# A change to a kernel

A Trainium2 kernel in raw Bass. Each change is traced through the code before it is run; then its result is given, and at the end why.

## The inputs

From the reference program:

~~~python
kernel_name = 'mk_flamingo_gated_d1_seqx_r4_a3a7af'
~~~

The reference program's inputs, by name, type and shape:

~~~text
x: float32 [16, 256, 256]
ctx_1024: float32 [16, 256, 256]
g_xattn: float32 [1]
g_ffn: float32 [1]
L0_xattn_wq: float32 [256, 256]
L0_xattn_wk: float32 [256, 256]
L0_xattn_wv: float32 [256, 256]
L0_ffn_Wg: float32 [8, 256]
L0_ffn_W1: float32 [8, 704, 256]
L0_ffn_W2: float32 [8, 704, 256]
L0_ffn_W3: float32 [8, 256, 704]
~~~

## The kernel

This version passes the check below. Parts that the changes do not touch are left out, as marked.

~~~python
from contextlib import ExitStack
import numpy as np
import concourse.bass as bass
from concourse import mybir
ALU = mybir.AluOpType
ACT = mybir.ActivationFunctionType
F32 = mybir.dt.float32
BF16 = mybir.dt.bfloat16
F16 = mybir.dt.float16
I32 = mybir.dt.int32
U32 = mybir.dt.uint32
AX_X = mybir.AxisListType.X
P = 128
EPS = 1e-5
TOP_K = 2
ONE = 1 << 23
XN_EXP = 11
def gated_cross_attention_and_experts(nc, x, ctxT, g_xattn, g_ffn, wqT, wkT, wv, WgT, W1T, W2T, W3T, out):
    B, S, D = x.shape
    E = WgT.shape[1]
    H = W3T.shape[0]
    T = B * S
    KD = D // P
    KT = S // P
    NT = T // P
    KF = H // P
    HL = H - KF * P
    KH = KF + 1
    KM = 2 * KF + 1
    HM = KF * P
    HB = H // 2
    HEAD = 31
    ROW = D + 16
    W_AT, ID_AT = D, D + E
    RING = 8
    REGION = T + P
    MOE_TILES = (TOP_K * T + E * (P - 1)) // P
    BANK = 512
    ARENA = 6656
    COUNTED = B - 6
    ROWS = 4
    EARLY = 16
    LATE = MOE_TILES - EARLY
    PEELED = 12
# ... lines 45 to 48 left out
    PARTS = [(0, 0), (1, 0), (0, 1)]
    CONSTS = 2
    UNROLL = 8
# ... lines 52 to 58 left out
    xs = nc.dram_tensor("rows_by_expert", (E * REGION, ROW), F32, kind="Internal").ap()
    with ExitStack() as ctx:
        def sb(name, shape, dt=F32):
            return ctx.enter_context(nc.sbuf_tensor(name, shape, dt))
        def sem(name):
            return ctx.enter_context(nc.semaphore(name))
        psum = ctx.enter_context(nc.psum_tensor("psum", [P, 8, BANK], F32))
        bank = [psum[:, i, :] for i in range(8)]
        arena = ctx.enter_context(nc.sbuf_tensor("arena", [P, ARENA], F32))
        def carve(at, shape, rows=P):
            n = int(np.prod(shape))
            assert at + n <= ARENA
            names = " ".join("abcd"[:len(shape)])
            flat = arena[0:rows, at:at + n]
            if len(shape) == 1:
                return flat
            return flat.rearrange(f"p ({names}) -> p {names}", **dict(zip("abcd", shape)))
        w1 = [sb(f"w1_{n}", [P, KD, E * H], F16) for n in ("hi", "lo")]
        w2 = [sb(f"w2_{n}", [P, KD, E * H], F16) for n in ("hi", "lo")]
        w3 = [sb(f"w3_{n}", [P, KH, E * D], F16) for n in ("hi", "lo")]
        wg = [sb(f"wg_{n}", [P, KD, E], F16) for n in ("hi", "lo")]
        w12_in = sb("w12_in", [P, 2, KD, H])
        w3_in = sb("w3_in", [P, KH, D])
        ssq = sb("ssq", [P, 2])
        rt_ssq = sb("rt_ssq", [P, 1])
        rt_scale = sb("rt_scale", [P, 1], I32)
        rt_unscale = sb("rt_unscale", [P, 1], I32)
        rt_half = sb("rt_half", [P, 1], I32)
        halves = sb("halves", [P, 3, E], I32)
        w_scale = sb("w_scale", [P, 2], I32)
        w_unscale = sb("w_unscale", [P, 3, E], I32)
        wq_t = carve(5120, [KD, D])
        wk_t = carve(5632, [KD, D])
        wv_s = sb("wv_s", [P, KD, D])
        wg_s = sb("wg_s", [P, KD, E])
        qk = sb("qk", [P, KD, D])
        ident = sb("ident", [P, P])
        ident16 = sb("ident16", [P, P], F16)
        ones_f = sb("ones_f", [P, P])
        before = sb("before", [P, P], BF16)
        ones = sb("ones", [P, P], BF16)
# ... lines 100 to 106 left out
        gates = sb("gates", [P, 2])
        tanh_g = sb("tanh_g", [P, 2])
        silu_first = sb("silu_first", [P, 2])
        xa = sb("xa", [P, RING * KT, D])
        xn2r = sb("xn2r", [P, ROWS, KT, ROW])
        xn2f = carve(0, [KT, D])
# ... lines 113 to 115 left out
        mv2 = sb("mv2", [P, 2, KT, 2])
        var_eps = sb("var_eps", [P, 2, 2 * KT])
        rstd = sb("rstd", [P, 2, 2 * KT])
        shift = sb("shift", [P, 2, KT])
        wq_mean = sb("wq_mean", [P, KD])
        x_t = carve(3072, [KD, S])
        z_s = carve(3584, [KD, S])
# ... lines 123 to 126 left out
        sums = sb("sums", [P, 2, KT])
        rsum = sb("rsum", [P, KT])
        probs_t = carve(5632, [KT, S])
        xn2_t = carve(6144, [512]).bitcast(F16).rearrange("p (h c s) -> p h c s", h=2, c=KD)
        top8 = sb("top8", [P, KT, 8])
        idx8 = sb("idx8", [P, KT, 8], U32)
        hot = sb("hot", [P, KT, TOP_K, E])
        mask = sb("mask", [P, KT, E], BF16)
# ... lines 135 to 174 left out
        s_w = sem("s_w")
        s_gate = sem("s_gate")
        s_tanh = sem("s_tanh")
# ... lines 178 to 186 left out
        s_hi3 = sem("s_hi3")
        s_lo12 = sem("s_lo12")
        s_lo3 = sem("s_lo3")
        s_wg = sem("s_wg")
        s_rt_sq = sem("s_rt_sq")
        s_rt_ssq = sem("s_rt_ssq")
        s_rt_half = sem("s_rt_half")
        s_rt_scale = sem("s_rt_scale")
        s_pool = sem("s_pool")
        s_x2st = [sem(f"s_x2st{k}") for k in range(2)]
        s_xf = sem("s_xf")
        s_xh = sem("s_xh")
        s_shift = sem("s_shift")
        s_dummy = sem("s_dummy")
        s_x = [sem(f"s_x_{k}") for k in range(RING)]
        s_ctx = [sem(f"s_ctx{k}") for k in range(2)]
# ... lines 203 to 207 left out
        s_rstd = sem("s_rstd")
        s_xn2 = sem("s_xn2")
# ... lines 210 to 223 left out
        s_x2 = sem("s_x2")
        s_t2 = sem("s_t2")
        s_t2_copied = sem("s_t2_copied")
        s_rt = sem("s_rt")
        s_rcopy = sem("s_rcopy")
# ... lines 229 to 262 left out
        sc_ps = bank[3].rearrange("p (t s) -> p t s", t=KT)
        pt_ps = bank[4].rearrange("p (t s) -> p t s", t=KT)
        o_ps = bank[5].rearrange("p (t d) -> p t d", t=KT)
        t2_ps = bank[6].bitcast(F16).rearrange("p (h c s) -> p h c s", h=2, c=KD)
        rt_ps = bank[7][:, 0:KT * E]
        rank_ps = bank[7][:, 64:64 + KT * E]
        cnt_ps = bank[7][:, 128:128 + E]
        ssq_ps = bank[7][:, 192:194]
        rt_ssq_ps = bank[6][:, 0:1]
        g_ps = psum[:, 0:2, 0:HB]
        u_ps = psum[:, 2:4, 0:HB]
        y_ps = [bank[4 + k][:, 0:D] for k in range(2)]
        def at_least(eng, s, v):
            if not (isinstance(v, int) and v <= 0):
                eng.wait_ge(s, v)
# ... lines 278 to 284 left out
        def x_at(m):
            return KT * (m % RING)
        def live(m):
            return 0 <= m < B
# ... lines 289 to 370 left out
            def moe_step(i, j, k4, u, on):
                k = k4 % 2
                if on(i + 2):
                    wait_alone(sp, s_u, i + 1)
                    at = sp.value_load(row_i[0:1, bass.ds(i + 2, 1)], min_val=0, max_val=E * REGION - P)
                    rows = xs[bass.ds(at, P), 0:D].bitcast(F16)
                    sp.dma_start_transpose(xg_t[:, k].rearrange("p h c s -> p (h c) s"), rows).then_inc(s_xgt[k], 16)
                    wait_alone(sp, s_id, i + 1)
                    sp.dma_start(meta[:, k, :], xs[bass.ds(at, P), D:ROW]).then_inc(s_row[k], 16)
                if on(i):
                    wait_alone(sp, s_lo, i + 1)
                    wait_alone(sp, s_y, i - 1)
                    sp.dma_start_transpose(hid_t[k], hid_p[k]).then_inc(s_ht[k], 16)
                if isinstance(i, int) and PEELED - E // 2 <= i < PEELED:
                    for half in range(2):
                        pad(2 * (i - (PEELED - E // 2)) + half)
# ... lines 387 to 390 left out
        def _(pool):
# ... lines 392 to 406 left out
            pool.memset(done[:], 0.0)
            pool.memset(xn2r[:], 0.0)
            pool.wait_ge(s_pool, 5)
            pool.tensor_copy(ident16[:], ident[:])
            pool.iota(token[:], [[P, NT]], base=0, channel_multiplier=1)
            pool.iota(iota_e[:], [[1, E]], base=0, channel_multiplier=0, allow_small_or_imprecise_dtypes=True)
            pool.iota(region_of[:], [[REGION, E]], base=0, channel_multiplier=0, allow_small_or_imprecise_dtypes=True)
            pool.iota(iota_i[:], [[1, MOE_TILES]], base=0, channel_multiplier=0,
                      allow_small_or_imprecise_dtypes=True).then_inc(s_const, CONSTS)
            def deviations(n):
                k = n % 2
# ... lines 418 to 420 left out
                if live(n + 1):
                    pool.wait_ge(s_mv1, n + 2)
                at_least(pool, s_exp, min(n, B))
                if live(n - 2):
                    ins = pool.tensor_scalar(var_eps[:, k, 0:KT], mv2[:, k, :, 1], EPS, 2.0 ** (-2 * XN_EXP), ALU.add, ALU.mult)
                if live(n + 1):
                    ins = pool.tensor_scalar(var_eps[:, k, KT:2 * KT], mv1[:, 1 - k, :, 1], EPS, None, ALU.add)
                ins.then_inc(s_ve, 1)
                pool.wait_ge(s_ve, n + 2)
                pool.tensor_tensor(rstd[:, k, a:b], var_eps[:, k, a:b], neg_half[:, a:b], ALU.pow).then_inc(s_rstd, 1)
            def scatter(m):
                k = m % 2
                pool.wait_ge(s_slot, m + 1)
                for t in range(KT):
                    for c in range(TOP_K):
                        col = t * TOP_K + c
                        pool.indirect_dma_start(
                            out=xs[:, :], out_offset=bass.IndirectOffsetOnAxis(ap=slot_i[:, k, col:col + 1], axis=0),
                            in_=xn2r[:, m % ROWS, t, :], in_offset=None).then_inc(s_scat[k], 16)
            def low_rows(m):
                r = m % ROWS
                pool.wait_ge(s_xf, m + 1)
                pool.wait_ge(s_xh, m + 1)
                pool.tensor_tensor(xn2r[:, r, :, D // 2:D].bitcast(F16), xn2f,
                                   xn2r[:, r, :, 0:D // 2].bitcast(F16), ALU.subtract).then_inc(s_xn2, 1)
            for n in range(-1, B + 2):
                deviations(n)
                if live(n - 5):
                    scatter(n - 5)
                if live(n - 2):
                    low_rows(n - 2)
            scatter(B - 3)
            for k in range(2):
                pool.wait_ge(s_x2st[k], 16 * (B // 2))
            pool.wait_ge(s_dummy, 16)
# ... lines 456 to 476 left out
        def _(act):
            act.wait_ge(s_qk, 1)
            act.activation(qk[:], z_ps, ACT.Copy).then_inc(s_qk_copied, 1)
            def router_weights(n):
                if isinstance(n, int) and n == 0:
                    act.wait_ge(s_gate, 32)
                    act.activation(tanh_g[:], gates[:], ACT.Tanh).then_inc(s_tanh, 1)
                    act.wait_ge(s_w, 32)
                    act.activation(wg[0][:].bitcast(BF16), wg_s[:], ACT.Square, accum_out=rt_ssq[:]).then_inc(s_rt_sq, 1)
                    act.wait_ge(s_tanh, 1)
                if isinstance(n, int) and n == 1:
                    act.wait_ge(s_rt_scale, 1)
                    act.activation(wg[0][:], wg_s[:], ACT.Copy, scale=rt_scale[:].bitcast(F32)).then_inc(s_wg, 1)
            def copy_probs(m):
                act.wait_ge(s_pt, m + 1)
                act.activation(probs_t, pt_ps, ACT.Copy).then_inc(s_pt_copied, 1)
            def norm_rows(m):
                act.wait_ge(s_shift, m + 1)
                at_least(act, s_xn2, m)
                for t in range(KT):
                    ins = act.activation(xn2f[:, t, :], xa[:, x_at(m) + t, :], ACT.Identity,
                                         scale=rstd[:, m % 2, t:t + 1], bias=shift[:, m % 2, t:t + 1])
                ins.then_inc(s_xf, 1)
            def copy_rows(m):
                act.wait_ge(s_t2, m + 1)
                act.activation(xn2_t, t2_ps, ACT.Copy).then_inc(s_t2_copied, 1)
            def store_rows(m):
                act.wait_ge(s_x2, m + 1)
                at_least(act, s_x2st[m % 2], 16 * (m // 2))
                act.dma_start(out_v[m], xa[:, x_at(m):x_at(m) + KT, :]).then_inc(s_x2st[m % 2], 16)
            def exponents(m):
                k = m % 2
# ... lines 509 to 523 left out
                ins.then_inc(s_sq, 1)
            for n in range(-1, B):
                k, e = n % 2, n // 2
                router_weights(n)
                if live(n):
                    act.wait_ge(s_z, n + 1)
                    act.activation(z_s, z_ps, ACT.Copy).then_inc(s_z_copied, 1)
                    act.wait_ge(s_v, n + 1)
                    act.activation(v_s[:, k], v_ps, ACT.Copy, scale=tanh_g[:, 0:1]).then_inc(s_v_copied, 1)
                if live(n - 3):
                    copy_rows(n - 3)
                if live(n - 1):
                    copy_probs(n - 1)
                if live(n - 2):
                    norm_rows(n - 2)
                    store_rows(n - 2)
                if live(n):
                    act.wait_ge(s_scale, n + 1)
                    act.activation((w1, w2)[k][0][:, :, e * H:(e + 1) * H], w12_in[:, k], ACT.Copy,
                                   scale=w_scale[:, 0:1].bitcast(F32)).then_inc(s_hi12, 1)
                    exponents(n)
                if n == B - 1:
# ... lines 546 to 556 left out
            def gate(i, u):
                act.wait_ge(s_g, i + 1)
                at_least(act, s_hmul, i)
                act.activation(act_g, g_ps, ACT.Silu, scale=w_unscale[:, 0, bass.ds(expert[u], 1)].bitcast(F32)).then_inc(s_silu, 1)
            def high(i, j, k):
                act.wait_ge(s_hmul, i + 1)
                if not (isinstance(i, int) and i < 2):
                    act.wait_ge(s_ht[k], 16 * j)
                act.activation(hid_p[k][:, 0:H], hid.rearrange("p b h -> p (b h)"), ACT.Copy).then_inc(s_hi, 1)
            def moe_step(i, j, k4, u, on):
                k = k4 % 2
                at = i if isinstance(i, int) else None
                if at == 3:
                    copy_rows(B - 1)
                if on(i):
                    gate(i, u)
                    if at == 0:
                        copy_probs(B - 1)
                        copy_rows(B - 3)
                    if at == 1:
                        copy_rows(B - 2)
                    high(i, j, k)
                    if at == 0 or at == 1:
                        norm_rows(B - 2 + i)
                        store_rows(B - 2 + i)
                if on(i - 2):
                    act.wait_ge(s_y, i - 1)
                    act.wait_ge(s_wsum, i - 1)
                    if not (isinstance(i, int) and i < 4):
                        act.wait_ge(s_add[k], 16 * (j - 1))
                    w4 = (k4 + 2) % 4
                    act.activation(y_s[:, k, :], y_ps[k], ACT.Copy, scale=wsum[:, w4:w4 + 1]).then_inc(s_y_copied, 1)
            act.wait_ge(s_unit, 1)
            act.wait_ge(s_map, 1)
            over_moe_tiles(act, moe_step, lambda i, n: take_experts(act, held, expert, i, n), lambda: act.wait_ge(s_map, 2))
        @block.tensor
        def _(pe):
# ... lines 594 to 601 left out
            def turn(dst, src, rows, cols, ident=ident):
                for c in range(cols):
                    for t in range(rows):
                        ins = pe.transpose(dst[:, c, t * P:(t + 1) * P], src[:, t, c * P:(c + 1) * P], ident[:])
                return ins
            def product(dst, left, right):
                for t in range(2):
                    for c in range(2):
                        ins = pe.matmul(dst[:, t, :], left[:, c, t * P:(t + 1) * P], right[:, c, :],
                                        start=(c == 0), stop=(c == 1))
                return ins
            def turn_probs(m):
                pe.wait_ge(s_exp, m + 1)
                at_least(pe, s_pt_copied, m)
                turn(pt_ps, probs, KT, KT).then_inc(s_pt, 1)
            def rank(m):
                pe.wait_ge(s_rcopy, m + 1)
                pe.wait_ge(s_seen1, m + 1)
                pe.matmul(rank_ps, before[:], mask[:].rearrange("p t e -> p (t e)"), start=True, stop=False)
                pe.matmul(rank_ps, ones[:], seen[:, m % 2].rearrange("p t e -> p (t e)"),
                          start=False, stop=True).then_inc(s_rank, 1)
            def values(m):
                pe.wait_ge(s_pt_copied, m + 1)
                pe.wait_ge(s_v_copied, m + 1)
                at_least(pe, s_x2, m)
                product(o_ps, probs_t, v_s[:, m % 2]).then_inc(s_pv, 1)
            def turn_rows(m):
                pe.wait_ge(s_xn2, m + 1)
                at_least(pe, s_t2_copied, m)
                for h in range(2):
                    ins = turn(t2_ps[:, h], xn2r[:, m % ROWS, :, h * D // 2:(h + 1) * D // 2].bitcast(F16), KT, KD, ident16)
                ins.then_inc(s_t2, 1)
            def router(m):
                pe.wait_ge(s_t2_copied, m + 1)
                at_least(pe, s_rcopy, m)
                at_least(pe, s_place, m - 1)
                pe.wait_ge(s_wg, 2)
                for t in range(KT):
                    for q, (a, b) in enumerate(PARTS):
                        for c in range(KD):
                            ins = pe.matmul(rt_ps[:, t * E:(t + 1) * E], xn2_t[:, a, c, t * P:(t + 1) * P], wg[b][:, c, :],
                                            start=(q == 0 and c == 0), stop=(q == 2 and c == KD - 1))
                ins.then_inc(s_rt, 1)
            def count(m):
                pe.wait_ge(s_seen, m)
                pe.matmul(cnt_ps, ones[:], seen[:, m % 2, 0, :], start=True, stop=True).then_inc(s_cnt, 1)
            def weight_sum(u):
                pe.wait_ge(s_sq, u + 1)
                at_least(pe, s_half, u)
                w = 1 + u % 2
                pe.matmul(ssq_ps[:, 0:w], ones_f[:], ssq[:, 0:w], start=True, stop=True).then_inc(s_ssq, 1)
            for n in range(-1, B):
                k = n % 2
                if live(n):
# ... lines 656 to 661 left out
                    if n == 0:
                        pe.wait_ge(s_w, 32)
                    product(v_ps, ctx_s[:, k], wv_s).then_inc(s_v, 1)
                if n == 0:
                    pe.wait_ge(s_rt_sq, 1)
                    pe.matmul(rt_ssq_ps, ones_f[:], rt_ssq[:], start=True, stop=True).then_inc(s_rt_ssq, 1)
                if live(n - 3):
                    turn_rows(n - 3)
                if live(n - 1):
                    turn_probs(n - 1)
                if live(n):
                    pe.wait_ge(s_z_copied, n + 1)
                    pe.wait_ge(s_t1_copied, n + 1)
                    product(sc_ps, x_t, z_s).then_inc(s_sc, 1)
                if live(n - 3):
                    router(n - 3)
                if n == COUNTED + 4:
                    count(COUNTED)
                if live(n - 4):
                    rank(n - 4)
                if live(n):
                    weight_sum(n)
                if live(n - 1):
                    values(n - 1)
                if live(n + 1):
                    m = n + 1
                    pe.wait_ge(s_x[m % RING], 16 * (m // RING) + 16)
                    at_least(pe, s_t1_copied, m)
                    turn(t1_ps, xa[:, x_at(m):x_at(m) + KT, :], KT, KD).then_inc(s_t1, 1)
            pe.wait_ge(s_lo12, 2 * E)
            pe.wait_ge(s_map, 1)
            def to_hidden(ps, w, e, k):
                for b in range(2):
                    for q, (x_part, w_part) in enumerate(PARTS):
                        for c in range(KD):
                            ins = pe.matmul(ps[:, b, :], xg_t[:, k, x_part, c, :], w[w_part][:, c, bass.ds(e * H + b * HB, HB)],
                                            start=(q == 0 and c == 0), stop=(q == 2 and c == KD - 1))
                return ins
# ... lines 700 to 709 left out
            def moe_step(i, j, k4, u, on):
                k = k4 % 2
                at = i if isinstance(i, int) else None
                if on(i):
                    pe.wait_ge(s_xgt[k], 16 * j + 16)
                    at_least(pe, s_silu, i)
                    if at == 0:
                        pe.wait_ge(s_t1_copied, B)
                    to_hidden(g_ps, w1, expert[u], k).then_inc(s_g, 1)
                    if at == 0:
                        turn_probs(B - 1)
                        turn_rows(B - 3)
                        pe.wait_ge(s_v_copied, B)
                    if at == 2 or at == 3:
                        router(B - 4 + i)
                        rank(B - 5 + i)
                    if at == 4:
                        rank(B - 1)
                        count(B)
                    at_least(pe, s_hmul, i)
                    to_hidden(u_ps, w2, expert[u], k).then_inc(s_u, 1)
                    if at == 0:
                        router(B - 3)
                        rank(B - 4)
                        values(B - 1)
                    if at == 1:
                        turn_rows(B - 2)
                if on(i - 2):
                    if at == 2:
                        pe.wait_ge(s_lo3, E)
                    pe.wait_ge(s_ht[k], 16 * j)
                    at_least(pe, s_y_copied, i - 3)
                    if at == 3:
                        pe.wait_ge(s_x2, B)
                    parts = [(c, 0, c) for c in range(KH)] + [(c, 1, c) for c in range(KH)] + [(KH + c, 0, c) for c in range(KF)]
                    for q, (c, w_part, r) in enumerate(parts):
                        ins = pe.matmul(y_ps[k], hid_t[k][:, c, :], w3[w_part][:, r, bass.ds(expert[u - 2] * D, D)],
                                        start=(q == 0), stop=(q == len(parts) - 1))
                    ins.then_inc(s_y, 1)
                    if at == 2:
                        turn_rows(B - 1)
            over_moe_tiles(pe, moe_step, take, lambda: pe.wait_ge(s_map, 2))
        @block.vector
        def _(dve):
            dve.wait_ge(s_const, CONSTS)
            def scales(half_exp, ssq_at, scale_at, s_h, s_s, n):
                dve.tensor_scalar(half_exp, ssq_at.bitcast(I32), 24, None, ALU.logical_shift_right).then_inc(s_h, 1)
                dve.wait_ge(s_h, n + 1)
                dve.tensor_scalar(scale_at, half_exp, -float(ONE), 203.0 * ONE, ALU.mult, ALU.add).then_inc(s_s, 1)
            def unscale(dst, half_exp, less):
                return dve.tensor_scalar(dst, half_exp, float(ONE), float((51 - less) * ONE), ALU.mult, ALU.add)
            def router_weights(n):
                if isinstance(n, int) and n == 0:
                    dve.wait_ge(s_rt_ssq, 1)
                    scales(rt_half[:], rt_ssq_ps, rt_scale[:], s_rt_half, s_rt_scale, 0)
                    unscale(rt_unscale[:], rt_half[:], XN_EXP)
                if isinstance(n, int) and n == 1:
                    dve.wait_ge(s_rt_scale, 1)
                    dve.wait_ge(s_wg, 1)
                    dve.scalar_tensor_tensor(out=wg[1][:], in0=wg_s[:], scalar=rt_scale[:].bitcast(F32), in1=wg[0][:],
                                             op0=ALU.mult, op1=ALU.subtract).then_inc(s_wg, 1)
            def lo12(u):
                e, k = u // 2, u % 2
                w = (w1, w2)[k]
                dve.wait_ge(s_hi12, u + 1)
                for c in range(KD):
                    ins = dve.scalar_tensor_tensor(out=w[1][:, c, e * H:(e + 1) * H], in0=w12_in[:, k, c],
                                                   scalar=w_scale[:, 0:1].bitcast(F32), in1=w[0][:, c, e * H:(e + 1) * H],
                                                   op0=ALU.mult, op1=ALU.subtract)
                ins.then_inc(s_lo12, 1)
            def lo3(e):
                dve.wait_ge(s_hi3, e + 1)
                dve.scalar_tensor_tensor(out=w3[1][:, :, e * D:(e + 1) * D], in0=w3_in[:], scalar=w_scale[:, 1:2].bitcast(F32),
                                         in1=w3[0][:, :, e * D:(e + 1) * D], op0=ALU.mult, op1=ALU.subtract).then_inc(s_lo3, 1)
# ... lines 784 to 804 left out
            def high_rows(m):
                k = m % 2
                dve.wait_ge(s_rstd, m + 4)
                dve.scalar_tensor_tensor(out=shift[:, k, :], in0=mv2[:, k, :, 0], scalar=-1.0, in1=rstd[:, k, 0:KT],
                                         op0=ALU.mult, op1=ALU.mult).then_inc(s_shift, 1)
                if m >= ROWS:
                    dve.wait_ge(s_scat[k], 16 * KT * TOP_K * (m // 2 - 1))
                for t in range(KT):
                    ins = dve.tensor_scalar(xn2r[:, m % ROWS, t, 0:D // 2].bitcast(F16), xa[:, x_at(m) + t, :], mv2[:, k, t, 0:1],
                                            rstd[:, k, t:t + 1], ALU.subtract, ALU.mult)
                ins.then_inc(s_xh, 1)
            def slots(m):
                k = m % 2
                dve.wait_ge(s_rank, m + 1)
                dve.tensor_tensor(place[:], rank_ps.rearrange("p (t e) -> p t e", t=KT),
                                  region_of[:].unsqueeze(1).to_broadcast([P, KT, E]), ALU.add).then_inc(s_place, 1)
                dve.wait_ge(s_place, m + 1)
                for c in range(TOP_K):
                    ins = dve.tensor_tensor(placed[:, :, c, :], hot[:, :, c, :], place[:], ALU.mult)
                ins.then_inc(s_placed, 1)
                dve.wait_ge(s_placed, m + 1)
                at_least(dve, s_scat[k], 16 * KT * TOP_K * (m // 2))
                with nc.allow_low_precision(reason="whole numbers below 2 ** 24"):
                    dve.tensor_reduce(slot_i[:, k, :], placed[:].rearrange("p t c e -> p (t c) e"), AX_X,
                                      ALU.add).then_inc(s_slot, 1)
# ... lines 830 to 854 left out
            def choose(m):
# ... lines 856 to 870 left out
                at_least(dve, s_rank, m)
                dve.tensor_tensor(mask[:], hot[:, :, 0, :], hot[:, :, 1, :], ALU.add).then_inc(s_mask, 1)
                dve.wait_ge(s_mask, m + 1)
                at_least(dve, s_seen, m)
                dve.tensor_tensor(seen[:, k, 1, :], seen[:, k, 0, :], mask[:, 0, :], ALU.add).then_inc(s_seen1, 1)
                dve.scalar_tensor_tensor(out=xn2r[:, m % ROWS, :, W_AT:W_AT + E], in0=rt_ps.rearrange("p (t e) -> p t e", t=KT),
                                         scalar=rt_unscale[:].bitcast(F32), in1=mask[:], op0=ALU.mult, op1=ALU.mult).then_inc(s_rcopy, 1)
                dve.wait_ge(s_seen1, m + 1)
                dve.tensor_tensor(seen[:, 1 - k, 0, :], seen[:, k, 1, :], mask[:, 1, :], ALU.add).then_inc(s_seen, 1)
            def units():
                dve.wait_ge(s_half, B)
                dve.wait_ge(s_tanh, 1)
                unscale(w_unscale[:, 0:2, :], halves[:, 0:2, :], XN_EXP)
                unscale(w_unscale[:, 2, :], halves[:, 2, :], 0)
                dve.tensor_scalar(h_unit[:, 0, :], halves[:, 0, :], -float(ONE), float((203 - HEAD) * ONE), ALU.mult, ALU.add)
                link(dve.tensor_scalar(h_unit[:, 1, :], halves[:, 0, :], float(ONE), float((51 + HEAD) * ONE), ALU.mult, ALU.add))
                link(dve.tensor_tensor(unscale_y[:], w_unscale[:, 1, :].bitcast(F32), w_unscale[:, 2, :].bitcast(F32), ALU.mult))
                dve.scalar_tensor_tensor(out=unscale_y[:], in0=unscale_y[:], scalar=tanh_g[:, 1:2], in1=h_unit[:, 1, :].bitcast(F32),
                                         op0=ALU.mult, op1=ALU.mult).then_inc(s_unit, 1)
            plan = [0]
            def link(ins):
                plan[0] += 1
                ins.then_inc(s_plan, 1)
                dve.wait_ge(s_plan, plan[0])
# ... lines 895 to 928 left out
            def other_tiles():
# ... lines 930 to 933 left out
                link(dve.scalar_tensor_tensor(out=tile_row[1], in0=tile_row[1], scalar=done[:, 0:1], in1=iota_i[0:1, 0:LATE],
                                              op0=ALU.add, op1=ALU.add))
                dve.tensor_scalar(row_i[:, EARLY:MOE_TILES], tile_row[1], float(P), pad_f[:, E - 1:E], ALU.mult, ALU.min).then_inc(s_map, 1)
            centre()
            for n in range(-2, B):
                k, e = n % 2, n // 2
                router_weights(n)
                if live(n - 4):
                    choose(n - 4)
                if live(n + 2):
                    first_moments(n + 2)
                if live(n - 2):
                    high_rows(n - 2)
                if live(n):
                    dve.wait_ge(s_ssq, n + 1)
                if n == COUNTED + 4:
                    dve.wait_ge(s_cnt, 1)
                    dve.tensor_scalar(cnt_i[:], cnt_ps[0:1], 0.0, None, ALU.add).then_inc(s_plan, 1)
                if live(n - 4):
                    slots(n - 4)
                if live(n):
                    half_exp = halves[:, k:1 + 2 * k, e]
                    scales(half_exp, ssq_ps[:, 0:1 + k], w_scale[:, 0:1 + k], s_half, s_scale, n)
                    maxima(n)
                if n == COUNTED + 4:
                    full_tiles()
                if n == B - 1:
                    lo12(n)
# ... lines 962 to 966 left out
                        lo3(e)
            units()
            lo3(E - 1)
            choose(B - 4)
            held = [dve.alloc_register(f"expert_{u}") for u in range(UNROLL)]
            expert = {}
            def combined(i, j, k, k4, e):
                dve.wait_ge(s_silu, i + 1)
                dve.wait_ge(s_u, i + 1)
                at_least(dve, s_hi, i)
                at_least(dve, s_lo, i)
                dve.scalar_tensor_tensor(out=hid, in0=u_ps, scalar=h_unit[:, 0, bass.ds(e, 1)].bitcast(F32), in1=act_g,
                                         op0=ALU.mult, op1=ALU.mult).then_inc(s_hmul, 1)
                dve.wait_ge(s_row[k], 16 * j + 16)
                at_least(dve, s_y_copied, i - 3)
                dve.tensor_tensor(wsum[:, k4:k4 + 1], meta[:, k, bass.ds(e, 1)], unscale_y[:, bass.ds(e, 1)], ALU.mult).then_inc(s_wsum, 1)
                if not (isinstance(i, int) and i < 4):
                    dve.wait_ge(s_add[k], 16 * (j - 1))
                dve.tensor_copy(id_s[:, k4:k4 + 1], meta[:, k, E:E + 1].bitcast(I32)).then_inc(s_id, 1)
            def low(i, k):
                dve.wait_ge(s_hi, i + 1)
                flat = hid.rearrange("p b h -> p (b h)")
                dve.tensor_tensor(hid_p[k][:, H:H + HL], flat[:, HM:H], hid_p[k][:, HM:H], ALU.subtract)
                dve.tensor_tensor(hid_p[k][:, H + HL:2 * H], flat[:, 0:HM], hid_p[k][:, 0:HM], ALU.subtract).then_inc(s_lo, 1)
            def moe_step(i, j, k4, u, on):
                k = k4 % 2
                at = i if isinstance(i, int) else None
                if at == 1 or at == 2:
                    choose(B - 4 + i)
                if at == 3:
                    slots(B - 2)
                    choose(B - 1)
                if at == 4:
                    dve.wait_ge(s_cnt, 2)
                    slots(B - 1)
                if on(i):
                    combined(i, j, k, k4, expert[u])
                    if at == 0:
                        high_rows(B - 2)
                        slots(B - 4)
                        residual(B - 1)
                    if at == 1:
                        high_rows(B - 1)
                    low(i, k)
                    if at == 1:
                        slots(B - 3)
                if at == 5:
                    pads()
                if at == 6:
                    other_tiles()
# ... lines 1017 to 1019 left out
def kernel(x, ctx_1024, g_xattn, g_ffn, L0_xattn_wq, L0_xattn_wk, L0_xattn_wv, L0_ffn_Wg, L0_ffn_W1, L0_ffn_W2, L0_ffn_W3):
# ... lines 1021 to 1038 left out
    for name, a in laid.items():
        a = np.ascontiguousarray(a)
        arrays[f"in_{name}"] = a
        args.append(nc.dram_tensor(f"in_{name}", a.shape, mybir.dt.from_np(a.dtype), kind="ExternalInput").ap())
    args.append(nc.dram_tensor("out_0", (x.shape[0] * x.shape[1] + P, x.shape[2]), F32, kind="ExternalOutput").ap())
# ... lines 1044 to 1047 left out
~~~

## The check

Each version is built for the chip and then run in the instruction-level simulator with its race detector on. The run must end, and the outputs must be finite and agree with the reference within bounds. A version can fail by a data race, a semaphore race, a deadlock, NaN or inf, wrong values, a read of memory that it has not written, or a refusal by the build. The simulator fills memory that was never written with NaN and refuses most reads of bytes that still belong to an earlier tile.

## Change 1, to the kernel above

~~~diff
--- before.py
+++ after.py
@@ -37,7 +37,7 @@
     MOE_TILES = (TOP_K * T + E * (P - 1)) // P
     BANK = 512
     ARENA = 6656
-    COUNTED = B - 6
+    COUNTED = B - 5
     ROWS = 4
     EARLY = 16
     LATE = MOE_TILES - EARLY
@@ -76,14 +76,9 @@
         w1 = [sb(f"w1_{n}", [P, KD, E * H], F16) for n in ("hi", "lo")]
         w2 = [sb(f"w2_{n}", [P, KD, E * H], F16) for n in ("hi", "lo")]
         w3 = [sb(f"w3_{n}", [P, KH, E * D], F16) for n in ("hi", "lo")]
-        wg = [sb(f"wg_{n}", [P, KD, E], F16) for n in ("hi", "lo")]
         w12_in = sb("w12_in", [P, 2, KD, H])
         w3_in = sb("w3_in", [P, KH, D])
         ssq = sb("ssq", [P, 2])
-        rt_ssq = sb("rt_ssq", [P, 1])
-        rt_scale = sb("rt_scale", [P, 1], I32)
-        rt_unscale = sb("rt_unscale", [P, 1], I32)
-        rt_half = sb("rt_half", [P, 1], I32)
         halves = sb("halves", [P, 3, E], I32)
         w_scale = sb("w_scale", [P, 2], I32)
         w_unscale = sb("w_unscale", [P, 3, E], I32)
@@ -91,9 +86,9 @@
         wk_t = carve(5632, [KD, D])
         wv_s = sb("wv_s", [P, KD, D])
         wg_s = sb("wg_s", [P, KD, E])
+        wg_c = sb("wg_c", [P, KD, E])
         qk = sb("qk", [P, KD, D])
         ident = sb("ident", [P, P])
-        ident16 = sb("ident16", [P, P], F16)
         ones_f = sb("ones_f", [P, P])
         before = sb("before", [P, P], BF16)
         ones = sb("ones", [P, P], BF16)
@@ -116,7 +111,6 @@
         mv2 = sb("mv2", [P, 2, KT, 2])
         var_eps = sb("var_eps", [P, 2, 2 * KT])
         rstd = sb("rstd", [P, 2, 2 * KT])
-        shift = sb("shift", [P, 2, KT])
         wq_mean = sb("wq_mean", [P, KD])
         x_t = carve(3072, [KD, S])
         z_s = carve(3584, [KD, S])
@@ -127,7 +121,7 @@
         sums = sb("sums", [P, 2, KT])
         rsum = sb("rsum", [P, KT])
         probs_t = carve(5632, [KT, S])
-        xn2_t = carve(6144, [512]).bitcast(F16).rearrange("p (h c s) -> p h c s", h=2, c=KD)
+        x2_t = carve(6144, [KD, S])
         top8 = sb("top8", [P, KT, 8])
         idx8 = sb("idx8", [P, KT, 8], U32)
         hot = sb("hot", [P, KT, TOP_K, E])
@@ -187,16 +181,12 @@
         s_hi3 = sem("s_hi3")
         s_lo12 = sem("s_lo12")
         s_lo3 = sem("s_lo3")
+        s_wg_sum = sem("s_wg_sum")
         s_wg = sem("s_wg")
-        s_rt_sq = sem("s_rt_sq")
-        s_rt_ssq = sem("s_rt_ssq")
-        s_rt_half = sem("s_rt_half")
-        s_rt_scale = sem("s_rt_scale")
         s_pool = sem("s_pool")
         s_x2st = [sem(f"s_x2st{k}") for k in range(2)]
         s_xf = sem("s_xf")
         s_xh = sem("s_xh")
-        s_shift = sem("s_shift")
         s_dummy = sem("s_dummy")
         s_x = [sem(f"s_x_{k}") for k in range(RING)]
         s_ctx = [sem(f"s_ctx{k}") for k in range(2)]
@@ -263,12 +253,12 @@
         sc_ps = bank[3].rearrange("p (t s) -> p t s", t=KT)
         pt_ps = bank[4].rearrange("p (t s) -> p t s", t=KT)
         o_ps = bank[5].rearrange("p (t d) -> p t d", t=KT)
-        t2_ps = bank[6].bitcast(F16).rearrange("p (h c s) -> p h c s", h=2, c=KD)
+        t2_ps = bank[6].rearrange("p (c s) -> p c s", c=KD)
         rt_ps = bank[7][:, 0:KT * E]
         rank_ps = bank[7][:, 64:64 + KT * E]
         cnt_ps = bank[7][:, 128:128 + E]
         ssq_ps = bank[7][:, 192:194]
-        rt_ssq_ps = bank[6][:, 0:1]
+        wg_sum_ps = bank[6][:, 0:E]
         g_ps = psum[:, 0:2, 0:HB]
         u_ps = psum[:, 2:4, 0:HB]
         y_ps = [bank[4 + k][:, 0:D] for k in range(2)]
@@ -407,7 +397,6 @@
             pool.memset(done[:], 0.0)
             pool.memset(xn2r[:], 0.0)
             pool.wait_ge(s_pool, 5)
-            pool.tensor_copy(ident16[:], ident[:])
             pool.iota(token[:], [[P, NT]], base=0, channel_multiplier=1)
             pool.iota(iota_e[:], [[1, E]], base=0, channel_multiplier=0, allow_small_or_imprecise_dtypes=True)
             pool.iota(region_of[:], [[REGION, E]], base=0, channel_multiplier=0, allow_small_or_imprecise_dtypes=True)
@@ -422,6 +411,8 @@
                     pool.wait_ge(s_mv1, n + 2)
                 at_least(pool, s_exp, min(n, B))
                 if live(n - 2):
+                    at_least(pool, s_rcopy, n - 3)
+                if live(n - 2):
                     ins = pool.tensor_scalar(var_eps[:, k, 0:KT], mv2[:, k, :, 1], EPS, 2.0 ** (-2 * XN_EXP), ALU.add, ALU.mult)
                 if live(n + 1):
                     ins = pool.tensor_scalar(var_eps[:, k, KT:2 * KT], mv1[:, 1 - k, :, 1], EPS, None, ALU.add)
@@ -431,12 +422,19 @@
             def scatter(m):
                 k = m % 2
                 pool.wait_ge(s_slot, m + 1)
+                pool.wait_ge(s_xn2, m + 1)
                 for t in range(KT):
                     for c in range(TOP_K):
                         col = t * TOP_K + c
                         pool.indirect_dma_start(
                             out=xs[:, :], out_offset=bass.IndirectOffsetOnAxis(ap=slot_i[:, k, col:col + 1], axis=0),
                             in_=xn2r[:, m % ROWS, t, :], in_offset=None).then_inc(s_scat[k], 16)
+            def norm_rows(m):
+                at_least(pool, s_xn2, m)
+                for t in range(KT):
+                    ins = pool.tensor_scalar(xn2f[:, t, :], xa[:, x_at(m) + t, :], mv2[:, m % 2, t, 0:1],
+                                             rstd[:, m % 2, t:t + 1], ALU.subtract, ALU.mult)
+                ins.then_inc(s_xf, 1)
             def low_rows(m):
                 r = m % ROWS
                 pool.wait_ge(s_xf, m + 1)
@@ -445,11 +443,13 @@
                                    xn2r[:, r, :, 0:D // 2].bitcast(F16), ALU.subtract).then_inc(s_xn2, 1)
             for n in range(-1, B + 2):
                 deviations(n)
-                if live(n - 5):
-                    scatter(n - 5)
+                if live(n - 2):
+                    pool.wait_ge(s_rstd, n + 2)
+                    norm_rows(n - 2)
+                if live(n - 4):
+                    scatter(n - 4)
                 if live(n - 2):
                     low_rows(n - 2)
-            scatter(B - 3)
             for k in range(2):
                 pool.wait_ge(s_x2st[k], 16 * (B // 2))
             pool.wait_ge(s_dummy, 16)
@@ -477,29 +477,16 @@
         def _(act):
             act.wait_ge(s_qk, 1)
             act.activation(qk[:], z_ps, ACT.Copy).then_inc(s_qk_copied, 1)
-            def router_weights(n):
-                if isinstance(n, int) and n == 0:
-                    act.wait_ge(s_gate, 32)
-                    act.activation(tanh_g[:], gates[:], ACT.Tanh).then_inc(s_tanh, 1)
-                    act.wait_ge(s_w, 32)
-                    act.activation(wg[0][:].bitcast(BF16), wg_s[:], ACT.Square, accum_out=rt_ssq[:]).then_inc(s_rt_sq, 1)
-                    act.wait_ge(s_tanh, 1)
-                if isinstance(n, int) and n == 1:
-                    act.wait_ge(s_rt_scale, 1)
-                    act.activation(wg[0][:], wg_s[:], ACT.Copy, scale=rt_scale[:].bitcast(F32)).then_inc(s_wg, 1)
+            def gates_of_branches():
+                act.wait_ge(s_gate, 32)
+                act.activation(tanh_g[:], gates[:], ACT.Tanh).then_inc(s_tanh, 1)
+                act.wait_ge(s_tanh, 1)
             def copy_probs(m):
                 act.wait_ge(s_pt, m + 1)
                 act.activation(probs_t, pt_ps, ACT.Copy).then_inc(s_pt_copied, 1)
-            def norm_rows(m):
-                act.wait_ge(s_shift, m + 1)
-                at_least(act, s_xn2, m)
-                for t in range(KT):
-                    ins = act.activation(xn2f[:, t, :], xa[:, x_at(m) + t, :], ACT.Identity,
-                                         scale=rstd[:, m % 2, t:t + 1], bias=shift[:, m % 2, t:t + 1])
-                ins.then_inc(s_xf, 1)
             def copy_rows(m):
                 act.wait_ge(s_t2, m + 1)
-                act.activation(xn2_t, t2_ps, ACT.Copy).then_inc(s_t2_copied, 1)
+                act.activation(x2_t, t2_ps, ACT.Copy).then_inc(s_t2_copied, 1)
             def store_rows(m):
                 act.wait_ge(s_x2, m + 1)
                 at_least(act, s_x2st[m % 2], 16 * (m // 2))
@@ -524,18 +511,18 @@
                 ins.then_inc(s_sq, 1)
             for n in range(-1, B):
                 k, e = n % 2, n // 2
-                router_weights(n)
+                if n == 0:
+                    gates_of_branches()
                 if live(n):
                     act.wait_ge(s_z, n + 1)
                     act.activation(z_s, z_ps, ACT.Copy).then_inc(s_z_copied, 1)
                     act.wait_ge(s_v, n + 1)
                     act.activation(v_s[:, k], v_ps, ACT.Copy, scale=tanh_g[:, 0:1]).then_inc(s_v_copied, 1)
-                if live(n - 3):
-                    copy_rows(n - 3)
+                if live(n - 2):
+                    copy_rows(n - 2)
                 if live(n - 1):
                     copy_probs(n - 1)
                 if live(n - 2):
-                    norm_rows(n - 2)
                     store_rows(n - 2)
                 if live(n):
                     act.wait_ge(s_scale, n + 1)
@@ -566,18 +553,15 @@
             def moe_step(i, j, k4, u, on):
                 k = k4 % 2
                 at = i if isinstance(i, int) else None
-                if at == 3:
+                if at == 2:
                     copy_rows(B - 1)
                 if on(i):
                     gate(i, u)
                     if at == 0:
                         copy_probs(B - 1)
-                        copy_rows(B - 3)
-                    if at == 1:
                         copy_rows(B - 2)
                     high(i, j, k)
                     if at == 0 or at == 1:
-                        norm_rows(B - 2 + i)
                         store_rows(B - 2 + i)
                 if on(i - 2):
                     act.wait_ge(s_y, i - 1)
@@ -626,21 +610,18 @@
                 at_least(pe, s_x2, m)
                 product(o_ps, probs_t, v_s[:, m % 2]).then_inc(s_pv, 1)
             def turn_rows(m):
-                pe.wait_ge(s_xn2, m + 1)
+                pe.wait_ge(s_x2, m + 1)
                 at_least(pe, s_t2_copied, m)
-                for h in range(2):
-                    ins = turn(t2_ps[:, h], xn2r[:, m % ROWS, :, h * D // 2:(h + 1) * D // 2].bitcast(F16), KT, KD, ident16)
-                ins.then_inc(s_t2, 1)
+                turn(t2_ps, xa[:, x_at(m):x_at(m) + KT, :], KT, KD).then_inc(s_t2, 1)
             def router(m):
                 pe.wait_ge(s_t2_copied, m + 1)
                 at_least(pe, s_rcopy, m)
                 at_least(pe, s_place, m - 1)
-                pe.wait_ge(s_wg, 2)
-                for t in range(KT):
-                    for q, (a, b) in enumerate(PARTS):
-                        for c in range(KD):
-                            ins = pe.matmul(rt_ps[:, t * E:(t + 1) * E], xn2_t[:, a, c, t * P:(t + 1) * P], wg[b][:, c, :],
-                                            start=(q == 0 and c == 0), stop=(q == 2 and c == KD - 1))
+                pe.wait_ge(s_wg, 1)
+                for t in range(KT):
+                    for c in range(KD):
+                        ins = pe.matmul(rt_ps[:, t * E:(t + 1) * E], x2_t[:, c, t * P:(t + 1) * P], wg_c[:, c, :],
+                                        start=(c == 0), stop=(c == KD - 1))
                 ins.then_inc(s_rt, 1)
             def count(m):
                 pe.wait_ge(s_seen, m)
@@ -663,22 +644,23 @@
                         pe.wait_ge(s_w, 32)
                     product(v_ps, ctx_s[:, k], wv_s).then_inc(s_v, 1)
                 if n == 0:
-                    pe.wait_ge(s_rt_sq, 1)
-                    pe.matmul(rt_ssq_ps, ones_f[:], rt_ssq[:], start=True, stop=True).then_inc(s_rt_ssq, 1)
-                if live(n - 3):
-                    turn_rows(n - 3)
+                    for c in range(KD):
+                        ins = pe.matmul(wg_sum_ps, ones_f[:], wg_s[:, c, :], start=(c == 0), stop=(c == KD - 1))
+                    ins.then_inc(s_wg_sum, 1)
+                if live(n - 2):
+                    turn_rows(n - 2)
                 if live(n - 1):
                     turn_probs(n - 1)
                 if live(n):
                     pe.wait_ge(s_z_copied, n + 1)
                     pe.wait_ge(s_t1_copied, n + 1)
                     product(sc_ps, x_t, z_s).then_inc(s_sc, 1)
+                if live(n - 2):
+                    router(n - 2)
+                if n == COUNTED + 3:
+                    count(COUNTED)
                 if live(n - 3):
-                    router(n - 3)
-                if n == COUNTED + 4:
-                    count(COUNTED)
-                if live(n - 4):
-                    rank(n - 4)
+                    rank(n - 3)
                 if live(n):
                     weight_sum(n)
                 if live(n - 1):
@@ -718,22 +700,22 @@
                     to_hidden(g_ps, w1, expert[u], k).then_inc(s_g, 1)
                     if at == 0:
                         turn_probs(B - 1)
-                        turn_rows(B - 3)
+                        turn_rows(B - 2)
                         pe.wait_ge(s_v_copied, B)
-                    if at == 2 or at == 3:
-                        router(B - 4 + i)
-                        rank(B - 5 + i)
+                    if at == 2:
+                        router(B - 1)
+                        rank(B - 2)
                     if at == 4:
                         rank(B - 1)
                         count(B)
                     at_least(pe, s_hmul, i)
                     to_hidden(u_ps, w2, expert[u], k).then_inc(s_u, 1)
                     if at == 0:
-                        router(B - 3)
-                        rank(B - 4)
+                        router(B - 2)
+                        rank(B - 3)
                         values(B - 1)
                     if at == 1:
-                        turn_rows(B - 2)
+                        turn_rows(B - 1)
                 if on(i - 2):
                     if at == 2:
                         pe.wait_ge(s_lo3, E)
@@ -746,8 +728,6 @@
                         ins = pe.matmul(y_ps[k], hid_t[k][:, c, :], w3[w_part][:, r, bass.ds(expert[u - 2] * D, D)],
                                         start=(q == 0), stop=(q == len(parts) - 1))
                     ins.then_inc(s_y, 1)
-                    if at == 2:
-                        turn_rows(B - 1)
             over_moe_tiles(pe, moe_step, take, lambda: pe.wait_ge(s_map, 2))
         @block.vector
         def _(dve):
@@ -758,16 +738,12 @@
                 dve.tensor_scalar(scale_at, half_exp, -float(ONE), 203.0 * ONE, ALU.mult, ALU.add).then_inc(s_s, 1)
             def unscale(dst, half_exp, less):
                 return dve.tensor_scalar(dst, half_exp, float(ONE), float((51 - less) * ONE), ALU.mult, ALU.add)
-            def router_weights(n):
-                if isinstance(n, int) and n == 0:
-                    dve.wait_ge(s_rt_ssq, 1)
-                    scales(rt_half[:], rt_ssq_ps, rt_scale[:], s_rt_half, s_rt_scale, 0)
-                    unscale(rt_unscale[:], rt_half[:], XN_EXP)
-                if isinstance(n, int) and n == 1:
-                    dve.wait_ge(s_rt_scale, 1)
-                    dve.wait_ge(s_wg, 1)
-                    dve.scalar_tensor_tensor(out=wg[1][:], in0=wg_s[:], scalar=rt_scale[:].bitcast(F32), in1=wg[0][:],
-                                             op0=ALU.mult, op1=ALU.subtract).then_inc(s_wg, 1)
+            def centre_router():
+                dve.wait_ge(s_wg_sum, 1)
+                for c in range(KD):
+                    ins = dve.scalar_tensor_tensor(out=wg_c[:, c, :], in0=wg_sum_ps, scalar=-1.0 / D, in1=wg_s[:, c, :],
+                                                   op0=ALU.mult, op1=ALU.add)
+                ins.then_inc(s_wg, 1)
             def lo12(u):
                 e, k = u // 2, u % 2
                 w = (w1, w2)[k]
@@ -805,8 +781,6 @@
             def high_rows(m):
                 k = m % 2
                 dve.wait_ge(s_rstd, m + 4)
-                dve.scalar_tensor_tensor(out=shift[:, k, :], in0=mv2[:, k, :, 0], scalar=-1.0, in1=rstd[:, k, 0:KT],
-                                         op0=ALU.mult, op1=ALU.mult).then_inc(s_shift, 1)
                 if m >= ROWS:
                     dve.wait_ge(s_scat[k], 16 * KT * TOP_K * (m // 2 - 1))
                 for t in range(KT):
@@ -873,15 +847,18 @@
                 dve.wait_ge(s_mask, m + 1)
                 at_least(dve, s_seen, m)
                 dve.tensor_tensor(seen[:, k, 1, :], seen[:, k, 0, :], mask[:, 0, :], ALU.add).then_inc(s_seen1, 1)
-                dve.scalar_tensor_tensor(out=xn2r[:, m % ROWS, :, W_AT:W_AT + E], in0=rt_ps.rearrange("p (t e) -> p t e", t=KT),
-                                         scalar=rt_unscale[:].bitcast(F32), in1=mask[:], op0=ALU.mult, op1=ALU.mult).then_inc(s_rcopy, 1)
+                dve.wait_ge(s_rstd, m + 4)
+                for t in range(KT):
+                    ins = dve.scalar_tensor_tensor(out=xn2r[:, m % ROWS, t, W_AT:W_AT + E], in0=rt_ps[:, t * E:(t + 1) * E],
+                                                   scalar=rstd[:, k, t:t + 1], in1=mask[:, t, :], op0=ALU.mult, op1=ALU.mult)
+                ins.then_inc(s_rcopy, 1)
                 dve.wait_ge(s_seen1, m + 1)
                 dve.tensor_tensor(seen[:, 1 - k, 0, :], seen[:, k, 1, :], mask[:, 1, :], ALU.add).then_inc(s_seen, 1)
             def units():
                 dve.wait_ge(s_half, B)
                 dve.wait_ge(s_tanh, 1)
                 unscale(w_unscale[:, 0:2, :], halves[:, 0:2, :], XN_EXP)
-                unscale(w_unscale[:, 2, :], halves[:, 2, :], 0)
+                unscale(w_unscale[:, 2, :], halves[:, 2, :], XN_EXP)
                 dve.tensor_scalar(h_unit[:, 0, :], halves[:, 0, :], -float(ONE), float((203 - HEAD) * ONE), ALU.mult, ALU.add)
                 link(dve.tensor_scalar(h_unit[:, 1, :], halves[:, 0, :], float(ONE), float((51 + HEAD) * ONE), ALU.mult, ALU.add))
                 link(dve.tensor_tensor(unscale_y[:], w_unscale[:, 1, :].bitcast(F32), w_unscale[:, 2, :].bitcast(F32), ALU.mult))
@@ -937,25 +914,26 @@
             centre()
             for n in range(-2, B):
                 k, e = n % 2, n // 2
-                router_weights(n)
-                if live(n - 4):
-                    choose(n - 4)
+                if n == 0:
+                    centre_router()
+                if live(n - 3):
+                    choose(n - 3)
                 if live(n + 2):
                     first_moments(n + 2)
                 if live(n - 2):
                     high_rows(n - 2)
                 if live(n):
                     dve.wait_ge(s_ssq, n + 1)
-                if n == COUNTED + 4:
+                if n == COUNTED + 3:
                     dve.wait_ge(s_cnt, 1)
                     dve.tensor_scalar(cnt_i[:], cnt_ps[0:1], 0.0, None, ALU.add).then_inc(s_plan, 1)
-                if live(n - 4):
-                    slots(n - 4)
+                if live(n - 3):
+                    slots(n - 3)
                 if live(n):
                     half_exp = halves[:, k:1 + 2 * k, e]
                     scales(half_exp, ssq_ps[:, 0:1 + k], w_scale[:, 0:1 + k], s_half, s_scale, n)
                     maxima(n)
-                if n == COUNTED + 4:
+                if n == COUNTED + 3:
                     full_tiles()
                 if n == B - 1:
                     lo12(n)
@@ -967,7 +945,7 @@
                         lo3(e)
             units()
             lo3(E - 1)
-            choose(B - 4)
+            choose(B - 3)
             held = [dve.alloc_register(f"expert_{u}") for u in range(UNROLL)]
             expert = {}
             def combined(i, j, k, k4, e):
@@ -991,8 +969,8 @@
             def moe_step(i, j, k4, u, on):
                 k = k4 % 2
                 at = i if isinstance(i, int) else None
-                if at == 1 or at == 2:
-                    choose(B - 4 + i)
+                if at == 1:
+                    choose(B - 2)
                 if at == 3:
                     slots(B - 2)
                     choose(B - 1)
@@ -1003,13 +981,11 @@
                     combined(i, j, k, k4, expert[u])
                     if at == 0:
                         high_rows(B - 2)
-                        slots(B - 4)
+                        slots(B - 3)
                         residual(B - 1)
                     if at == 1:
                         high_rows(B - 1)
                     low(i, k)
-                    if at == 1:
-                        slots(B - 3)
                 if at == 5:
                     pads()
                 if at == 6:
~~~

### Trace

1. Hunks, in order.
 - `COUNTED = B - 5`: counted batches, now of the other parity.
 - `wg`, `rt_*`, `ident16` and `shift` go; `wg_c` [P,KD,E] F32 comes; `x2_t` F32 [KD,S] replaces `xn2_t` at arena 6144.
 - Semaphores: `s_rt_*` and `s_shift` go, `s_wg_sum` comes.
 - `t2_ps` becomes F32 over bank 6; `wg_sum_ps` is bank 6, columns 0:E.
 - Pool: ident16 copy dropped; `s_rcopy` wait in `deviations`; `norm_rows` moves here; `scatter` waits `s_xn2` and runs at n-4.
 - ACT: gates only; `copy_rows(n-2)`; tail calls moved.
 - PE: wg sum; `turn_rows` reads `xa`; fp32 router; router, rank and count one iteration earlier; tail moved.
 - DVE: `centre_router`; weight column scaled by `rstd`; third unscale uses XN_EXP; choose and slots at n-3; tail moved.

2. Arithmetic. The ones matmul puts the sum of Wg over D on every partition. `wg_c = wg_s - sum/D`, so x2 @ wg_c equals (x2 - mean) @ Wg. `choose` then multiplies by `rstd`. That rstd comes from `var_eps` scaled by 2^-22 and raised by `neg_half`, so it carries 2^11. The row weight is therefore 2^11 too large. `unscale(w_unscale[:, 2, :], halves[:, 2, :], XN_EXP)` takes 2^-11 into `unscale_y`, which multiplies that weight in `combined`. The factors cancel. Selection by row is unaffected, since rstd is positive and common to a row.

3. First writers. `wg_c` is written by `centre_router` before `s_wg` reaches 1, and router waits `s_wg, 1`. `wg_s` is read by PE after `pe.wait_ge(s_w, 32)` at n=0, the count that ACT formerly used for the same tile. `x2_t` is 512 floats, 6144..6656, the same bytes as `xn2_t` and exactly within ARENA. `t2_ps` is 512 F32, one full bank. fp32 transposes with the fp32 `ident` match. Pool operands are `xa`, `mv2`, `rstd` and `xn2f`, all SBUF. DVE takes one PSUM tensor in each new instruction.

4. Bank 6: can `turn_rows(0)` clobber `wg_sum_ps` before DVE reads it? It waits `s_x2, 1`. The printed tail has `residual(B-1)` at tile 0, and `s_x2` comes after DVE's n=0 `centre_router` on a strictly FIFO engine if residual lies at the loop's later part; the body of that call is left out. The former tenant `rt_ssq_ps` was read by DVE at the same n=0 place. For `turn_rows(0)` at PE n=2, an independent chain exists: PE waits `s_z_copied, 2` at n=1, from ACT n=1, which follows ACT n=0's `s_scale, 1`, issued by DVE after `centre_router`. That closes it without residual.

5. Bank 7: do DVE reads meet PE writes? DVE n reads rt in `choose(n-3)`, then rank and ssq after `s_ssq, n+1`. PE n writes `router(n-2)` after `at_least(pe, s_rcopy, m)`, that is choose(n-3) done, which in DVE order follows `scales(n-1)` and slots(n-4). Then come rank(n-3) and weight_sum(n), and DVE waits for the last of them. At n=2 router(0) has no rcopy wait, but PE waited `s_z_copied, 3`, which follows ACT's `s_scale, 2`, so scales(1) has read. choose(n-3) itself follows DVE's wait for ssq of n-1, after which PE's next bank 7 write awaits it. Accumulation groups of the bank run one after another, so their start flags harm nothing.

6. Tail of bank 7. At tile 0 PE runs router(B-2), awaiting rcopy B-2 from `choose(B - 3)` before the tiles, then rank(B-3). DVE slots(B-3) waits `s_rank`. choose(B-2) at tile 1 follows in DVE order. router(B-1) at tile 2 waits rcopy B-1 and place B-2. rank(B-2) follows, and DVE's slots(B-2) waits for it. rank(B-1) waits rcopy B, count(B) follows, and DVE waits `s_cnt, 2` before slots(B-1). Ordered.

7. `seen` and count. With COUNTED = B-5, count runs at PE n=B-2 and reads `seen[:, (B-5)%2, 0]`, written by choose(B-6) at DVE n=B-3. The next writer of that half, choose(B-4) at DVE n=B-1, waits `s_rank, B-4`, so rank(B-5), issued just after count, is done. The parity moves with it. The wait on scatters before the first tiles is left out; the new parity of COUNTED matters there too.

8. Pool order: can `rstd` and `mv2` be overwritten early? deviations(n) writes rstd of parity n for batch n-2; its former batch n-4 is last read by choose(n-4). `at_least(pool, s_rcopy, n - 3)` waits exactly for that, and high_rows(n-4) precedes it on DVE. Pool's own reads of rstd, in norm_rows(n-4), are complete once low_rows(n-4) has passed its `s_xf` wait, which Pool meets before deviations(n). For mv2, Pool `norm_rows(m)` is a new reader. The next batch of that parity, m+2, is handled by DVE after `high_rows(m+1)`, if residual(m+2) runs where tile 0's `residual(B-1)` follows `high_rows(B-2)`. high_rows(m+1) waits `s_rstd, m+5`, deviations(m+3), which Pool issues after norm_rows(m). Each Q7 core runs its own partitions in order, and the increment needs all of them, as the Trainium skill's GPSIMD Engine Reference says.

9. `xn2f` and the row ring. norm_rows(m) waits `s_xn2, m` before overwriting xn2f; low_rows waits `s_xf, m+1`. scatter(m) waits `s_slot` and the added `s_xn2, m+1`. high_rows(m) for m≥4 waits scatters of m-4: m=6 asks 128, two scatters of 64. Weights by choose(m) come on DVE after high_rows(m): n=m+3 against m+2; in the tail, tile 1 after 0, and 3 after 1. Their reader is covered by `s_slot`.

10. Deadlock, middle n. Pool n: deviations(n) needs choose(n-4) from DVE n-1; scatter(n-4) needs slots(n-4), also n-1; low_rows(n-2) needs high_rows(n-2), DVE n, which needs only deviations(n), already issued. choose(n-3) at DVE n needs `s_rstd, n+1`, Pool n-1. No cycle. Last trip, n=B+1: rcopy B-2 from choose(B-3); scatter(B-3) from tile 0's slots; low_rows(B-1) from tile 1's high_rows. All earlier than what waits on them.

11. PE/ACT tail: turn_rows(B-2) at tile 0, ACT copy_rows(B-2) after gate(0), router(B-2) after u. turn_rows(B-1) at tile 1 waits `s_x2, B` from tile 0's residual; copy_rows(B-1) opens ACT tile 2; router(B-1) at PE tile 2 follows g(2). copy_rows(m) writes x2_t only after turn_rows(m), which PE issues after router(m-1). Increments of `s_t2`, `s_rt` and `s_rank` total B each, in batch order.

12. `xa` has new readers: Pool norm_rows and PE turn_rows(m), at PE n=m+2. The load into that slot is batch m+8; `load_x` is left out, so its wait cannot be checked. What can be said is distance: PE reaches turn_rows(m) six iterations before transposing batch m+8. No printed line shows a conflict.

13. Weighing. The renumbering is consistent across Pool, ACT, PE and DVE, the scale factor is compensated, and the new WAR on rstd has its own wait. The riskiest new access is turn_rows(m) reading `xa` on PE: `pe.wait_ge(s_x2, m + 1)` closes the write side, while the reload side lies in left-out code, as does the scatter wait for an odd COUNTED. The printed lines point to a version that should pass.

Verdict before the run: it passes the check (chance of passing: 69 in 100).

### Result

The version passed the check. It also gave the right result on a Trainium2 chip.

## Why change 1 passed

A near version failed with a data race:

~~~text
RaceCondition: Single-core race (core 0)
READ(xn2r) without proper synchronization with prior op WRITE(xn2r) which is Pool instruction #177, but this READ is only synchronized with Pool instructions through #172. The current op is SDMA packets on SWDGE queue 0 (qPoolDynamic) engines 0,1,2,3,4,5,6,7,8,9,10,11,12,13,14,15 (#62 on engine 0).
Prior Instruction I-1377 :  PL TensorTensor wait:S[s_xh]>=16 out=[dt.float16@xn2r_set+3520:[[4352, 128], [544, 2], [1, 256]]] in=[dt.float32@arena_set:[[6656, 128], [1, 512]], dt.float16@xn2r_set+3264:[[4352, 128], [544, 2], [1, 256]]] op=AluOpType.subtract  update:S[s_xn2]++1
[cut]
~~~

From that version to this one:

~~~diff
--- before.py
+++ after.py
@@ -423,4 +423,5 @@
                 k = m % 2
                 pool.wait_ge(s_slot, m + 1)
+                pool.wait_ge(s_xn2, m + 1)
                 for t in range(KT):
                     for c in range(TOP_K):
~~~

The change cut the path that used to order `scatter(m)` behind `low_rows(m)`. Before it, PE's `turn_rows(m)` waited `s_xn2, m + 1`, and router, choose, rank and slots followed, so `s_slot` implied that the low halves of the `xn2r` rows were written. Now `turn_rows` waits `s_x2` and reads `xa`, so that path no longer covers `low_rows(m)`. For every batch but the last, `norm_rows(m + 1)` on Pool still waits `s_xn2, m + 1` ahead of `scatter(m)`; the last batch has no such successor. Pool issues `low_rows(m)` before `scatter(m)`, but issue is not completion: the indirect DMA's engines read SBUF on their own.

The added line in `scatter`, `pool.wait_ge(s_xn2, m + 1)`, restores the order, since `low_rows` increments `s_xn2` on its subtract.

The near version lacks just that line. Its message names the pair: the Pool TensorTensor subtract, waiting `s_xh` at 16 and updating `s_xn2`, writes `xn2r`; SDMA packets on the SWDGE queue read it, synchronized only through Pool instruction #172 while the write is #177. That write is `low_rows(15)`, in row slot 15 % 4 = 3, which fits the printed offset 3520. It is the last batch, since `B` is 16.

The rule comes from the message, and the skill pages agree that completion is known by a semaphore. The reuse of `rstd` after `choose(n - 4)` is a separate hazard, held by `at_least(pool, s_rcopy, n - 3)`.

The trace in hindsight. Step 9 decided it: "scatter(m) waits `s_slot` and the added `s_xn2, m+1`", though it did not say that the old order through `turn_rows` was gone. Step 13 ranked `turn_rows` reading `xa` as the riskiest access; the near run points to the scatter instead.

Step 5 holds: at n=2 the wait for `s_z_copied, 3` does stand before router(0), and it follows ACT's `s_scale, 2`.

Step 10 is false in saying that high_rows(n-2) "needs only deviations(n)": from m = 4 on it also waits for the scatters through batch m-4, as step 9 says. Pool issues scatter(n-6) at its n-2, so no cycle follows.

Step 12 miscounts: `turn_rows(m)` runs at PE n=m+2 and batch m+8 is transposed at n=m+7, which is five iterations later, not six.

Step 8 leans on the left-out residual, 12 on `load_x`, 7 on left-out scatter waits; step 4 closes its case without residual. The pass settles these doubts for the simulator's run, and the chip gave the right result.

To carry over. When a change makes a consumer's chain start from another producer, list what the removed wait also ordered, and check that each indirect DMA issued on Pool is still ordered behind the completion of the Pool instruction that wrote its source, by a wait (its own or one passed on through other engines) or an explicit drain.
